# A change to a kernel

A Trainium2 kernel in Tile for eight cores. Each change is traced through the code before it is run; then its result is given, and at the end why.

## The inputs

From the reference program:

~~~python
kernel_name = 'mk_decoder_preln_d1_seqx_r8_98e815'
~~~

The reference program's inputs, by name, type and shape, before any split over the cores:

~~~text
x: bfloat16 [32, 128, 128]
ctx_1024: bfloat16 [32, 128, 128]
L0_attn_W_query: bfloat16 [128, 128]
L0_attn_W_key: bfloat16 [128, 128]
L0_attn_W_value: bfloat16 [128, 128]
L0_xattn_w_q: bfloat16 [128, 128]
L0_xattn_b_q: bfloat16 [128]
L0_xattn_w_k: bfloat16 [128, 128]
L0_xattn_b_k: bfloat16 [128]
L0_xattn_w_v: bfloat16 [128, 128]
L0_xattn_b_v: bfloat16 [128]
L0_xattn_w_o: bfloat16 [128, 128]
L0_xattn_b_o: bfloat16 [128]
L0_ffn_gate_w: bfloat16 [8, 128]
L0_ffn_w1: bfloat16 [8, 128, 512]
L0_ffn_b1: bfloat16 [8, 512]
L0_ffn_w2: bfloat16 [8, 512, 128]
L0_ffn_b2: bfloat16 [8, 128]
~~~

## The kernel

This version passes the check below. Parts that the changes do not touch are left out, as marked.

~~~python
import ml_dtypes
import numpy as np
from concourse import bass, mybir
from concourse.libnrt import PhysicalAddress, get_dma_mask_from_physical
from concourse.libnrt import logical_to_physical_core_id
BF = mybir.dt.bfloat16
F32 = mybir.dt.float32
I32 = mybir.dt.int32
ALU = mybir.AluOpType
ACT = mybir.ActivationFunctionType
AX = mybir.AxisListType
ENG = mybir.EngineType
P = 128
NB = 4
NE = 8
NF = 4
# ... lines 17 to 23 left out
def _consts():
    tok = np.arange(P)
    mask_kq = (tok[:, None] <= tok[None, :]).astype(np.float32)
    neg_qk = np.where(mask_kq.T > 0, 0.0, -1e9)
    hm = np.stack([((tok // 8) % 4 == r) for r in range(4)], axis=1).astype(np.float32)
    return np.concatenate([mask_kq, neg_qk, hm], axis=1).astype(ml_dtypes.bfloat16)
class Obj:
    pass
class Buf:
# ... lines 33 to 39 stand in the diff
        self.busy = busy or {}
        self.t0 = t0
    def op(self, eng, dur, fn, r=(), w=(), ready=0, mode="n", bias=0):
        i = len(self.ops)
        o = Obj()
        o.eng = eng if isinstance(eng, dict) else {eng: dur}
        o.fn, o.ready, o.mode, o.i, o.bias = fn, ready, mode, i, bias
        o.deps = set()
        o.bufs = {k for k in (*r, *w) if isinstance(k, Buf)}
        for k in o.bufs:
            k.left += 1
        for k in r:
            if k in self.last_w:
                o.deps.add(self.last_w[k])
        for k in w:
            if k in self.last_w:
                o.deps.add(self.last_w[k])
            o.deps |= self.readers.get(k, set())
        for k in w:
            self.last_w[k] = i
            self.readers[k] = set()
        for k in r:
            self.readers.setdefault(k, set()).add(i)
        o.deps.discard(i)
        self.ops.append(o)
        return i
# ... lines 66 to 72 left out
    def run(self, filler=None):
# ... lines 74 to 80 left out
        free = {e: self.t0 for e in "PADG"}
        slots = {k: [self.t0] * n for k, n in self.SLOTS.items()}
        mode = "n"
        left = {o.i for o in ops}
        waiting = {o.i: len(o.deps) for o in ops}
        ready = {o.i for o in ops if not o.deps}
        order = []
        while left:
            best = []
            for i in ready:
                o = ops[i]
                need = {}
                for bf in o.bufs:
                    if bf.slot is None:
                        need.setdefault(bf.kind, []).append(bf)
                tb = o.ready
                ok = True
                for k, v in need.items():
                    av = sorted(x for x in slots[k] if x is not None)
                    if len(av) < len(v):
                        ok = False
                        break
                    tb = max(tb, av[len(v) - 1])
                if not ok:
                    continue
                for e, dur in o.eng.items():
                    t = max(tb, free[e])
                    for d in o.deps:
                        t = max(t, ops[d].end + self.lat(ops[d].e, e))
                    dd = dur + (110 if e == "P" and o.mode != mode else 0)
                    best.append((t, t + dd, o.prio, i, e, dd))
            assert best, "no operation can run"
            mine = {}
            for c in best:
                if c[3] not in mine or c[1] < mine[c[3]][1]:
                    mine[c[3]] = c
            first = min(mine.values(), key=lambda c: (c[0], -c[2]))
            pick = first
            for c in mine.values():
                if c[4] == first[4] and c[2] > pick[2] and c[0] <= first[0] + 0.35 * first[5]:
                    pick = c
# ... lines 122 to 127 stand in the diff
            for bf in o.bufs:
                if bf.slot is None:
                    av = slots[bf.kind]
                    j = min((x, q) for q, x in enumerate(av) if x is not None)[1]
                    bf.slot, av[j] = j, None
                bf.left -= 1
                if bf.left == 0:
                    slots[bf.kind][bf.slot] = end + 150
            order.append(o)
            left.discard(i)
            ready.discard(i)
            for u in users[i]:
# ... lines 140 to 151 stand in the diff
    nc = tc.nc
    out = outs[0]
    bfc_d = nc.inline_tensor(_consts(), name="bfc")
    with (
        tc.sbuf_pool(name="const", bufs=1) as cp,
        tc.sbuf_pool(name="work", bufs=1) as wp,
        tc.psum_pool(name="psM", bufs=1) as pM,
    ):
        nc.scalar.preload_act_table_set("natural_log_exp_and_others")
        ident = cp.tile([P, P], BF, name="ident")
        nc.gpsimd.memset(ident[:], 0.0)
        nc.gpsimd.affine_select(
            out=ident[:], in_=ident[:], compare_op=ALU.not_equal, fill=1.0, base=0, pattern=[[-1, P]], channel_multiplier=1
        )
        ident = ident[:]
        x = cp.tile([P, NB, P], BF, name="x")
        ctx = cp.tile([P, NB, P], BF, name="ctx")
        xd = ins["x"].rearrange("b t d -> t b d")
        cd = ins["ctx_1024"].rearrange("b t d -> t b d")
        W = {}
        def ldw(eng, n):
            W[n] = cp.tile([P, P], BF, name=n)
            eng.dma_start(out=W[n][:], in_=ins[n][:, :])
        bfc = cp.tile([P, 2 * P + 4], BF, name="bfcs")
        cols = cp.tile([P, 2], BF, name="cols")
        gw = cp.tile([NE, P], BF, name="gw")
        b2 = cp.tile([NE, P], BF, name="b2")
        bo = cp.tile([1, P], BF, name="bo")
        nc.sync.dma_start(out=x[:, 0:1], in_=xd[:, 0:1])
        ldw(nc.scalar, "L0_attn_W_query")
# ... lines 182 to 195 left out
        mask = bfc[:, 0:P]
        neg = bfc[:, P : 2 * P]
        hm = bfc[:, 2 * P :]
# ... lines 199 to 201 left out
        w2 = cp.tile([P, NE, NF, P], BF, name="w2")
        w1d = ins["L0_ffn_w1"]
        def ldw1(e):
            nc.sync.dma_start(out=w1r[:, e : e + 2], in_=w1d[e : e + 2].rearrange("e d f -> d e f"))
            nc.sync.dma_start(out=w1l[:, e : e + 2], in_=w1d[e : e + 2, P - 1, :].unsqueeze(0).broadcast_to([P, 2, NF * P]))
        def ldw2(e):
            nc.sync.dma_start(out=w2[:, e : e + 4], in_=ins["L0_ffn_w2"][e : e + 4].rearrange("e (p a) h -> p e a h", a=NF))
# ... lines 209 to 215 left out
        dz = cp.tile([P, P], BF, name="dz")
        nc.vector.memset(dz[:], 0.0)
        ones = cp.tile([1, P], BF, name="ones")
        nc.vector.memset(ones[:], 1.0)
        onec = cp.tile([P, 1], BF, name="onec")
        nc.vector.memset(onec[:], 1.0)
        epst = cp.tile([P, 1], F32, name="epst")
        nc.vector.memset(epst[:], EPS)
        V1 = wp.tile([P, NB, P + 1], BF, name="V1")
        nc.vector.memset(V1[:, :, P:], 1.0)
        Vx = wp.tile([P, NB, 16, 9], BF, name="Vx")
        nc.vector.memset(Vx[:, :, :, 8:], 1.0)
        xn3 = wp.tile([P, NB, P], BF, name="xn3")
        nc.vector.memset(xn3[:, :, P - 1 :], 1.0)
        Rall = wp.tile([P, NB, 17], F32, name="Rall")
        xnT = wp.tile([P, NB, P], BF, name="xnT")
        G = wp.tile([P, NB, P], BF, name="G")
        x1 = wp.tile([P, NB, P], F32, name="x1")
        x2 = wp.tile([P, NB, P], F32, name="x2")
        QT = wp.tile([P, NB, P], BF, name="QT")
# ... lines 236 to 246 stand in the diff
        gwT = cp.tile([P, NE], BF, name="gwT")
        gwf = cp.tile([NE, 1], F32, name="gwf")
        gw2 = cp.tile([NE, P], BF, name="gw2")
        NR = NB * 17
        t1 = wp.tile([P, NR], F32, name="t1")
# ... lines 252 to 271 stand in the diff
            else:
                nc.vector.tensor_copy(o, i)
        CP128 = {"A": 158, "D": 131}
# ... lines 275 to 288 stand in the diff
        E_ = per("E", [16, P], BF)
        PT_ = per("PT", [16, P], BF)
        On_ = per("On", [16, 8], BF)
        OT_ = per("OT", [P], BF)
        t8_ = per("t8", [8], F32)
        nm_ = per("nm", [1], F32)
        ex_ = per("ex", [NE], F32)
        sm_ = per("sm", [1], F32)
        rr_ = per("rr", [1], F32)
        gg_ = per("gg", [NE], F32)
# ... lines 299 to 330 stand in the diff
                lambda e: nc.tensor.matmul(ap(m2)[:, :P], lhsT=xnT[:, b], rhs=W["L0_attn_W_value"][:], start=True, stop=True),
                r=[K("xnT")],
                w=[m2],
# ... lines 334 to 343 stand in the diff
            pl.op(
                "D",
                263,
                lambda e: nc.vector.scalar_tensor_tensor(out=x1[:, b], in0=ap(m4)[:, 0:P], scalar=r16, in1=xb, op0=ALU.mult, op1=ALU.add),
# ... lines 348 to 356 stand in the diff
                lambda e: nc.tensor.matmul(ap(m5)[:, :P], lhsT=W["L0_xattn_w_q"][:], rhs=xn2T_[b], start=True, stop=True),
                r=[K("xn2T")],
                w=[m5],
                ready=5400,
            )
            def qt(e):
                if e == "A":
                    nc.scalar.activation(QT[:, b], ap(m5)[:, :P], ACT.Identity, bias=bq8[:], scale=float(8**-0.5))
                else:
                    nc.vector.tensor_scalar(out=QT[:, b], in0=ap(m5)[:, :P], scalar1=float(8**-0.5), scalar2=bq8[:], op0=ALU.mult, op1=ALU.add)
# ... lines 367 to 376 stand in the diff
                        for r in range(4):
                            nc.tensor.matmul(
                                ap(sb[i])[:, r * P : (r + 1) * P],
                                lhsT=KTm[32 * j : 32 * j + 32, b, r],
                                rhs=QT[32 * j : 32 * j + 32, b],
# ... lines 382 to 388 stand in the diff
                    pl.op(
                        "A",
                        478,
                        lambda e, Ej=Ej, s=sb[i]: nc.scalar.activation(Ej.rearrange("p h q -> p (h q)"), ap(s), ACT.Exp),
# ... lines 393 to 434 stand in the diff
            pl.op("D", 69, lambda e: nc.vector.tensor_scalar(out=nm, in0=t8[:, 0:1], scalar1=-1.0, scalar2=None, op0=ALU.mult), r=[K("t8")], w=[K("nm")])
            pl.op(
                "A",
                244,
                lambda e: nc.scalar.activation(ex, ap(m)[:, :NE], ACT.Exp, bias=nm, scale=1.0, accum_out=sm),
                r=[m, K("nm")],
                w=[K("ex"), K("sm")],
            )
            pl.op("D", 75, lambda e: nc.vector.reciprocal(rr, sm), r=[K("sm")], w=[K("rr")])
            pl.op(
                "D",
                133,
                lambda e: nc.vector.scalar_tensor_tensor(out=gg, in0=ap(m)[:, :NE], scalar=t8[:, 1:2], in1=ex, op0=ALU.is_ge, op1=ALU.mult),
                r=[m, K("t8"), K("ex")],
# ... lines 449 to 458 stand in the diff
            K = lambda n: (n, b)
# ... lines 460 to 466 stand in the diff
                    for a in range(NF):
                        nc.tensor.matmul(ap(hp)[:, a * P : (a + 1) * P], lhsT=wv[:, a], rhs=xn3T[:, b], start=True, stop=True)
                pl.op("P", 4 * 68, f1, r=[K("xn3T"), ("w1", e_)], w=[hp])
                def relu(e, hp=hp, hT=hT):
                    hf = hT.rearrange("p a t -> p (a t)")
                    if e == "A":
                        nc.scalar.activation(hf, ap(hp), ACT.Relu)
                    else:
# ... lines 475 to 500 stand in the diff
                        lambda e, tk=tk: nc.gpsimd.tensor_tensor(out=tm[:, 0], in0=tm[:, 0], in1=tk, op=ALU.add),
# ... lines 502 to 529 stand in the diff
            pl.op("A", 158, lambda e: nc.scalar.activation(BT[:], ap(m)[:, :P], ACT.Copy, scale=float(P**-0.5)), r=[m], w=["BT"], bias=2000)
# ... lines 531 to 540 stand in the diff
                    lambda e, b=b, m=m: nc.tensor.matmul(ap(m)[:, :P], lhsT=W["L0_xattn_w_k"][:], rhs=ctxT[:, b], start=True, stop=True),
                    r=[K("ctxT")],
                    w=[m],
# ... lines 544 to 560 stand in the diff
                    lambda e, b=b, m2=m2: nc.tensor.matmul(ap(m2)[:, :P], lhsT=ctxT[:, b], rhs=W["L0_xattn_w_v"][:], start=True, stop=True),
                    r=[K("ctxT")],
                    w=[m2],
                )
# ... lines 565 to 573 stand in the diff
            pl.op("P", 2 * mm(P), bop, w=[m], ready=8000)
            pl.op("D", 198, lambda e: nc.vector.tensor_copy(bo2[:], ap(m)[0:1, :P]), r=[m], w=["bo2"])
            pl.op("D", 69, lambda e: nc.vector.tensor_copy(gwf[:], gw[:, P - 1 : P]), w=["gwf"], ready=8000)
# ... lines 577 to 585 stand in the diff
                    "G",
                    1105,
                    lambda e, e_=e_: nc.gpsimd.tensor_tensor(out=w1[: P - 1, e_], in0=w1r[: P - 1, e_], in1=w1l[: P - 1, e_], op=ALU.subtract),
                    w=[("w1", e_)],
                    ready=arr[e_ // 2],
                    bias=3000 - 300 * e_,
                )
        def plan_check(pl):
            Rf = Rall[:].rearrange("p b c -> p (b c)")
            rk = [("rx", b) for b in range(NB)] + [("R16", b) for b in range(NB)]
            pl.op("D", 110, lambda e: nc.vector.tensor_scalar(out=t1[:], in0=Rf, scalar1=LO, scalar2=None, op0=ALU.is_ge), r=rk, w=["t1"])
            pl.op(
                "D", 140, lambda e: nc.vector.scalar_tensor_tensor(out=t2[:], in0=Rf, scalar=HI, in1=t1[:], op0=ALU.is_le, op1=ALU.mult), r=rk + ["t1"], w=["t2"]
            )
            def red(e):
# ... lines 601 to 607 stand in the diff
        with tc.manual_schedule(engines=ALL):
            pl = Plan()
            plan_weights(pl)
            plan_ctx(pl)
            plan_small(pl)
            for b in range(NB):
                plan_attn(pl, b)
            for b in range(NB):
                plan_xattn(pl, b)
            for b in range(NB):
                plan_gates(pl, b)
            plan_check(pl)
            for b in PRE:
                plan_ffn(pl, b)
            pl.run(fill)
        okv = nc.values_load(oki[0:1, 0:1], min_val=0, max_val=P * NR)
        def exact(br):
            sb = {}
            for n, src in {"x": x, "xnT": xnT, "G": G, "V1": V1, "Vx": Vx, "KTm": KTm}.items():
                t = wp.tile([P] + list(src.shape[2:]), BF, name="s" + n)
                nc.vector.tensor_copy(t[:].unsqueeze(1), src[:, bass.ds(br, 1)])
                sb[n] = t
            def tile_(n, shape, dt):
                return wp.tile(shape, dt, name="z" + n)
            def ln(src, dst, n=P):
                st, mv, rs = tile_("st", [P, 6], F32), tile_("mv", [P, 2], F32), tile_("rs", [P, 1], F32)
                nc.vector.bn_stats(out=st[:], in_=src)
                nc.vector.bn_aggr(out=mv[:], in_=st[:])
                nc.scalar.activation(rs[:], mv[:, 1:2], ACT.Ln, bias=epst[:], scale=1.0)
# ... lines 637 to 645 stand in the diff
            nc.vector.tensor_reduce(out=m[:], in_=S0[:, :P], axis=AX.X, op=ALU.max, negate=True)
            nc.scalar.activation(Pt[:], S0[:, :P], ACT.Exp, bias=m[:], scale=1.0)
            tr(P1[:], Pt[:])
            nc.tensor.matmul(S0[:, : P + 1], lhsT=P1[:], rhs=sb["V1"][:], start=True, stop=True)
            r1 = tile_("r1", [P, 17], F32)
            x1s, x2s = tile_("x1", [P, P], F32), tile_("x2", [P, P], F32)
            nc.vector.reciprocal(r1[:, 16:17], S0[:, P : P + 1])
            nc.vector.scalar_tensor_tensor(out=x1s[:], in0=S0[:, 0:P], scalar=r1[:, 16:17], in1=sb["x"][:], op0=ALU.mult, op1=ALU.add)
            xns, xTs, QTs = tile_("xn", [P, P], BF), tile_("xT", [P, P], BF), tile_("QT", [P, P], BF)
            ln(x1s, xns)
# ... lines 656 to 664 stand in the diff
                        S0[:, r * P : (r + 1) * P], lhsT=QTs[32 * j : 32 * j + 32], rhs=sb["KTm"][32 * j : 32 * j + 32, r], start=True, stop=True
                    )
                nc.vector.tensor_tensor(out=Ss[:], in0=S0[:].rearrange("p (r k) -> p r k", r=4), in1=neg.unsqueeze(1).broadcast_to([P, 4, P]), op=ALU.add)
                nc.vector.tensor_reduce(out=mx[:], in_=Ss[:], axis=AX.X, op=ALU.max)
# ... lines 669 to 676 stand in the diff
            On, OT = tile_("On", [P, 16, 8], BF), tile_("OT", [P, P], BF)
            nc.vector.tensor_tensor(out=On[:], in0=O[:, :, 0:8], in1=r1[:, 0:16].unsqueeze(2).broadcast_to([P, 16, 8]), op=ALU.mult)
            tr(OT[:], On[:].rearrange("p h d -> p (h d)"))
            nc.tensor.matmul(S0[:, :P], lhsT=OT[:], rhs=W["L0_xattn_w_o"][:], start=True, stop=False)
            nc.tensor.matmul(S0[:, :P], lhsT=ones[:], rhs=bo2[:], start=False, stop=True)
            nc.vector.tensor_tensor(out=x2s[:], in0=S0[:, :P], in1=x1s[:], op=ALU.add)
            xn3s, xn3Ts = tile_("xn3", [P, P], BF), tile_("xn3T", [P, P], BF)
# ... lines 684 to 686 left out
            t8, ex, sm, gs = tile_("t8", [P, 8], F32), tile_("ex", [P, NE], F32), tile_("sm", [P, 1], F32), tile_("g", [P, NE], BF)
            nc.tensor.matmul(S0[:, :NE], lhsT=xn3Ts[:], rhs=gwT[:], start=True, stop=True)
            nc.vector.max(out=t8[:], in_=S0[:, :NE])
            nc.vector.tensor_scalar(out=m[:], in0=t8[:, 0:1], scalar1=-1.0, scalar2=None, op0=ALU.mult)
            nc.scalar.activation(ex[:], S0[:, :NE], ACT.Exp, bias=m[:], scale=1.0, accum_out=sm[:])
            nc.vector.reciprocal(sm[:], sm[:])
            nc.vector.scalar_tensor_tensor(out=ex[:], in0=S0[:, :NE], scalar=t8[:, 1:2], in1=ex[:], op0=ALU.is_ge, op1=ALU.mult)
            nc.vector.tensor_scalar(out=gs[:], in0=ex[:], scalar1=sm[:], scalar2=None, op0=ALU.mult)
            gTs = wp.tile([NE, P], BF, name="zgT")
            tr(gTs[:], gs[:])
            nc.tensor.matmul(S0[:, :P], lhsT=gTs[:], rhs=b2[:], start=True, stop=True)
# ... lines 698 to 703 stand in the diff
            w1e = wp.tile([P, NF * P], BF, name="w1e")
            w2e = wp.tile([P, NF, P], BF, name="w2e")
            ge = wp.tile([P, NPRE], F32, name="ge")
            nc.vector.tensor_copy(w1e[:].unsqueeze(1), w1[:, bass.ds(er, 1)])
            nc.vector.tensor_copy(w2e[:].unsqueeze(1), w2[:, bass.ds(er, 1)])
            nc.vector.tensor_copy(ge[:].unsqueeze(2), g[:, 0:NPRE, bass.ds(er, 1)])
# ... lines 710 to 719 stand in the diff
            tmp = wp.tile([P, NPRE, P], F32, name="tmpx")
            nc.vector.tensor_tensor(out=tmp[:], in0=yp, in1=ge[:].unsqueeze(2).broadcast_to([P, NPRE, P]), op=ALU.mult)
            nc.vector.tensor_tensor(out=acc, in0=acc, in1=tmp[:], op=ALU.add)
        with tc.If(okv != P * NR, preferred_fallthrough_block=False):
            with tc.For_i(0, NB) as br:
                exact(br)
            accx = wp.tile([P, NPRE, P], F32, name="accx")
            nc.vector.tensor_copy(accx[:], base[:, 0:NPRE])
            with tc.For_i(0, NE) as er:
                ffn_exact(er, accx[:])
            nc.vector.tensor_copy(ob[:, 0:NPRE], accx[:])
        recv = cp.tile([P, 8, NB, P], BF, name="recv")
        def send(cc, sem, b0, b1):
            nc.sync.dma_start(out=out[b0:b1].rearrange("b t d -> t b d"), in_=ob[:, b0:b1])
            for arm in tc.SwitchCoreId([ENG.Pool, ENG.SP]):
# ... lines 735 to 742 left out
                    for b in range(b0, b1):
                        nc.sync.dma_start(out=out[4:32].rearrange("(r b) t d -> t r b d", r=7)[:, :, b], in_=recv[:, 1:8, b])
                else:
                    pa_ = PhysicalAddress.from_phys(phys[0] % 128, node_id=arm.node_id_4)
                    cc.remote_dma(recv[:, rank, b0:b1], ob[:, b0:b1], remote_sem=sem, pid=pa_.pnc, routing_id=pa_.rid, dma_engine_mask=masks[rank])
        with tc.collective(replica_groups=[list(range(8))], shared_outs=[recv[:]], sems=1 + len(POST)) as cc:
            send(cc, cc.sems[0], 0, NPRE)
# ... lines 750 to 755 stand in the diff
~~~

## The check

Each version is built for the chip and then run in the instruction-level simulator with its race detector on. The run must end, and the outputs must be finite and agree with the reference within bounds. A version can fail by a data race, a semaphore race, a deadlock, NaN or inf, wrong values, a read of memory that it has not written, or a refusal by the build. The simulator fills memory that was never written with NaN and refuses most reads of bytes that still belong to an earlier tile. Tile gives a tile its slot at its first write; tiles of one tag take their slots in the order in which the code first writes them, while other ready work may be reordered; a deadlock over slots is found when the kernel is built. The race detector takes semaphore waits and drains, with what follows from them, as order. Queue order serves between TensorE's matmuls and transposes, except in the row-tile case below; on another engine it does not order a compute instruction's write after an earlier compute instruction's read, whatever the distance. It also counts as data races, when nothing orders them, two engines on one PSUM bank and 32-partition quadrant, reads included; two matmuls from different row tiles of one tiling mode into one bank and quadrant; and two Pool instructions in which different Q7 cores both read or both write the same 16 partitions, the cores being counted from each operand's start partition. A wait on an engine's compute instruction covers its earlier compute instructions. Most reads of SBUF or PSUM bytes last written under another tensor's name are refused, padding included.

## Change 1, to the kernel above

~~~diff
--- before.py
+++ after.py
@@ -33,7 +33,7 @@
     def __init__(self, kind):
         self.kind, self.slot, self.left = kind, None, 0
 class Plan:
-    SLOTS = {"S": 4, "T": 8, "M": 4, "Y": 2}
+    SLOTS = {"B": 8}
     def __init__(self, busy=None, t0=0.0):
         self.ops = []
         self.last_w, self.readers = {}, {}
@@ -122,6 +122,12 @@
             t, end, _, i, e, dd = pick
             o = ops[i]
             o.e, o.start, o.end = e, t, end
+            o.fill = []
+            if e == "P" and filler is not None and t - free[e] > 160:
+                av = [(x, q) for q, x in enumerate(slots["B"]) if x is not None and x < free[e] + 50]
+                if av:
+                    n = int((t - free[e] - 50) / (110 if t < 4300 else 62))
+                    o.fill.append((min(av)[1], t, min(n, 60)))
             free[e] = end
             if e == "P":
                 mode = o.mode
@@ -140,12 +146,10 @@
                 waiting[u] -= 1
                 if waiting[u] == 0:
                     ready.add(u)
-        pe_end = self.t0
         for o in order:
             if o.e == "P":
-                if filler is not None and o.start - pe_end > 160:
-                    filler(pe_end, o.start)
-                pe_end = max(pe_end, o.end)
+                for b, t, n in o.fill:
+                    filler(b, n)
             o.fn(o.e)
         return max(free.values())
 def kernel(tc, ins, outs):
@@ -236,11 +240,13 @@
         KTm = wp.tile([P, NB, 4, P], BF, name="KTm")
         xn3T = wp.tile([P, NB, P], BF, name="xn3T")
         g = wp.tile([P, NB, NE], BF, name="g")
+        gf = wp.tile([P, NB, NE], F32, name="gf")
         base = wp.tile([P, NB, P], F32, name="base")
         ob = wp.tile([P, NB, P], BF, name="ob")
         BT = cp.tile([P, P], BF, name="BT")
         wqkT = cp.tile([P, 2 * P], BF, name="wqkT")
         bq8 = cp.tile([P, 1], F32, name="bq8")
+        hmf = cp.tile([P, 4], F32, name="hmf")
         ctxT = cp.tile([P, NB, P], BF, name="ctxT")
         KT = cp.tile([P, NB, P], BF, name="KT")
         bo2 = cp.tile([1, P], BF, name="bo2")
@@ -252,20 +258,11 @@
         t2 = wp.tile([P, NR], F32, name="t2")
         cnt = wp.tile([P, 1], BF, name="cnt")
         oki = wp.tile([1, 1], I32, name="oki")
-        tbank = pM.tile([P, 8, P], BF, name="tbank")
-        mbank = [pM.tile([P, 512], F32, name=f"mbank{i}") for i in range(2)]
-        ybank = pM.tile([P, 2, 2, P], F32, name="ybank")
-        obank = [mbank[i][:, 260:404] for i in range(2)]
-        sbank = [pM.tile([P, 512], F32, name=f"sbank{i}") for i in range(4)]
-        dbank = mbank[1][:, 404:508]
+        banks = [pM.tile([P, 512], F32, name=f"bank{i}") for i in range(8)]
         def ap(bf):
-            if bf.kind == "T":
-                return tbank[:, bf.slot]
-            if bf.kind == "M":
-                return mbank[bf.slot % 2][:, bf.slot // 2 * 130 : bf.slot // 2 * 130 + 130]
-            if bf.kind == "Y":
-                return ybank[:, bf.slot]
-            return sbank[bf.slot][:]
+            return banks[bf.slot][:]
+        def apb(bf):
+            return banks[bf.slot][:, : P // 2].bitcast(BF)
         def copy(e, o, i):
             if e == "A":
                 nc.scalar.copy(o, i)
@@ -275,14 +272,15 @@
         CPF128 = {"A": 158, "D": 198}
         def mm(n):
             return 27 + 0.53 * n
-        def fill(t_from, t_to):
-            n = int((t_to - t_from - 40) / (110 if t_to < 4300 else 62))
-            for _ in range(min(n, 60)):
-                nc.tensor.matmul(dbank, lhsT=dz[:], rhs=dz[:, :104], start=True, stop=True)
+        def fill(b, n):
+            for _ in range(n):
+                nc.tensor.matmul(banks[b][:, :P], lhsT=dz[:], rhs=dz[:], start=True, stop=True)
         def per(name, shape, dt):
             t = wp.tile([P, NB] + shape, dt, name=name)
             return [t[:, b] for b in range(NB)]
-        st_, mv_, rs_ = per("st", [3, 6], F32), per("mv", [3, 2], F32), per("rs", [3], F32)
+        st_ = per("st", [3, 6], F32)
+        mv_ = wp.tile([P, NB, 3, 2], F32, name="mv")
+        rs_ = wp.tile([P, NB, 3], F32, name="rs")
         xn_ = per("xn", [2, P], BF)
         xn2T_ = per("xn2T", [P], BF)
         P1_ = per("P1", [P], BF)
@@ -299,32 +297,45 @@
         gT_ = wp.tile([NE, NB, P], BF, name="gT")
         hT_ = per("hT", [NE, NF, P], BF)
         tm_ = per("tm", [4, 2, P], F32)
-        def layernorm(pl, b, k, src, dst, rk, wk, n=P, ready=0, cost=256):
-            st, mv, rs = st_[b][:, k], mv_[b][:, k], rs_[b][:, k : k + 1]
-            pl.op("D", 202, lambda e: nc.vector.bn_stats(out=st, in_=src), r=[rk], w=[("st", b, k)], ready=ready)
-            pl.op("D", 75, lambda e: nc.vector.bn_aggr(out=mv, in_=st), r=[("st", b, k)], w=[("mv", b, k)])
-            pl.op("A", 188, lambda e: nc.scalar.activation(rs, mv[:, 1:2], ACT.Ln, bias=epst[:], scale=1.0), r=[("mv", b, k)], w=[("rs", b, k)])
-            pl.op("A", 94, lambda e: nc.scalar.activation(rs, rs, ACT.Exp, scale=-0.5), r=[("rs", b, k)], w=[("rs", b, k)])
-            pl.op(
-                "D",
-                cost,
-                lambda e: nc.vector.tensor_scalar(out=dst[:, 0:n], in0=src[:, 0:n], scalar1=mv[:, 0:1], scalar2=rs, op0=ALU.subtract, op1=ALU.mult),
-                r=[rk, ("mv", b, k), ("rs", b, k)],
-                w=[wk],
-            )
+        def layernorm(pl, bs, k, src, dst, rk, wk, n=P, ready=0, cost=256):
+            nb = len(bs)
+            for b in bs:
+                pl.op("D", 202, lambda e, b=b: nc.vector.bn_stats(out=st_[b][:, k], in_=src[:, b]), r=[(rk, b)], w=[("st", b, k)], ready=ready)
+            for b in bs:
+                pl.op("D", 75, lambda e, b=b: nc.vector.bn_aggr(out=mv_[:, b, k], in_=st_[b][:, k]), r=[("st", b, k)], w=[("mv", b, k)])
+            mvs = [("mv", b, k) for b in bs]
+            rss = [("rs", b, k) for b in bs]
+            rs = rs_[:, bs[0] : bs[-1] + 1, k]
+            pl.op("A", 188, lambda e: nc.scalar.activation(rs, mv_[:, bs[0] : bs[-1] + 1, k, 1], ACT.Ln, bias=epst[:], scale=1.0), r=mvs, w=rss)
+            pl.op("A", 94, lambda e: nc.scalar.activation(rs, rs, ACT.Exp, scale=-0.5), r=rss, w=rss)
+            for b in bs:
+                pl.op(
+                    "D",
+                    cost,
+                    lambda e, b=b: nc.vector.tensor_scalar(
+                        out=dst(b)[:, 0:n],
+                        in0=src[:, b, 0:n],
+                        scalar1=mv_[:, b, k, 0:1],
+                        scalar2=rs_[:, b, k : k + 1],
+                        op0=ALU.subtract,
+                        op1=ALU.mult,
+                    ),
+                    r=[(rk, b), ("mv", b, k), ("rs", b, k)],
+                    w=[(wk, b)],
+                )
         def transpose1(pl, dst, src, rk, wk):
-            t = Buf("T")
-            pl.op("P", mm(P), lambda e: nc.tensor.transpose(ap(t), src, ident), r=[rk, "ident"], w=[t])
-            pl.op(CP128, 0, lambda e: copy(e, dst, ap(t)), r=[t], w=[wk])
+            t = Buf("B")
+            pl.op("P", mm(P), lambda e: nc.tensor.transpose(apb(t), src, ident), r=[rk, "ident"], w=[t])
+            pl.op(CP128, 0, lambda e: copy(e, dst, apb(t)), r=[t], w=[wk])
         def plan_attn(pl, b):
             K = lambda n: (n, b)
             xb = x[:, b]
-            layernorm(pl, b, 0, xb, xn_[b][:, 0], K("x"), K("xn"), ready=2070 if b == 0 else 3650, cost=223)
+            if b < 2:
+                layernorm(pl, [0] if b == 0 else [1, 2, 3], 0, x, lambda b: xn_[b][:, 0], "x", "xn", ready=2070 if b == 0 else 3650, cost=223)
             transpose1(pl, xnT[:, b], xn_[b][:, 0], K("xn"), K("xnT"))
-            m = Buf("M")
+            m, m2 = Buf("B"), Buf("B")
             pl.op("P", mm(P), lambda e: nc.tensor.matmul(ap(m)[:, :P], lhsT=BT[:], rhs=xnT[:, b], start=True, stop=True), r=[K("xnT"), "BT"], w=[m])
             pl.op(CPF128, 0, lambda e: copy(e, G[:, b], ap(m)[:, :P]), r=[m], w=[K("G")])
-            m2 = Buf("M")
             pl.op(
                 "P",
                 mm(P),
@@ -334,10 +345,10 @@
                 ready=3900,
             )
             pl.op(CPF128, 0, lambda e: copy(e, V1[:, b, 0:P], ap(m2)[:, :P]), r=[m2], w=[K("V1")])
-            m3 = Buf("M")
+            m3 = Buf("B")
             pl.op("P", mm(P), lambda e: nc.tensor.matmul(ap(m3)[:, :P], lhsT=G[:, b], rhs=xnT[:, b], start=True, stop=True), r=[K("G"), K("xnT")], w=[m3])
             pl.op("A", 158, lambda e: nc.scalar.activation(P1_[b], ap(m3)[:, :P], ACT.Exp), r=[m3], w=[K("P1")])
-            m4 = Buf("M")
+            m4 = Buf("B")
             pl.op("P", mm(P), lambda e: nc.tensor.matmul(ap(m4)[:, : P + 1], lhsT=P1_[b], rhs=V1[:, b], start=True, stop=True), r=[K("P1"), K("V1")], w=[m4])
             r16 = Rall[:, b, 16:17]
             pl.op("D", 77, lambda e: nc.vector.reciprocal(r16, ap(m4)[:, P : P + 1]), r=[m4], w=[K("R16")])
@@ -348,9 +359,9 @@
                 r=[m4, K("R16"), K("x")],
                 w=[K("x1")],
             )
-            layernorm(pl, b, 1, x1[:, b], xn_[b][:, 1], K("x1"), K("xn2"))
+            layernorm(pl, [b], 1, x1, lambda b: xn_[b][:, 1], "x1", "xn2")
             transpose1(pl, xn2T_[b], xn_[b][:, 1], K("xn2"), K("xn2T"))
-            m5 = Buf("M")
+            m5 = Buf("B")
             pl.op(
                 "P",
                 mm(P),
@@ -367,10 +378,11 @@
             pl.op({"A": 251, "D": 260}, 0, qt, r=[m5, "bq8"], w=[K("QT")])
         def plan_xattn(pl, b):
             K = lambda n: (n, b)
-            Ov = obank[b % 2].rearrange("p (h d) -> p h d", h=16)
-            OK = ("O", b % 2)
+            OK = Buf("B")
+            def Ov():
+                return ap(OK)[:, : 16 * 9].rearrange("p (h d) -> p h d", h=16)
             for jj in range(2):
-                sb = [Buf("S"), Buf("S")]
+                sb = [Buf("B"), Buf("B")]
                 def qk(e, jj=jj, sb=sb):
                     for i in range(2):
                         j = 2 * jj + i
@@ -382,7 +394,7 @@
                                 start=True,
                                 stop=True,
                             )
-                pl.op("P", 8 * 68, qk, r=[K("QT"), K("KTm")], w=sb, mode="q")
+                pl.op("P", 8 * 68, qk, r=[K("QT")] + [("KTm", r) for r in range(4)], w=sb, mode="q")
                 for i in range(2):
                     j = 2 * jj + i
                     Ej, Pj = E_[b][:, 4 * j : 4 * j + 4], PT_[b][:, 4 * j : 4 * j + 4]
@@ -393,42 +405,42 @@
                         r=[sb[i]],
                         w=[K(("E", j))],
                     )
-                    pl.op(
-                        "D",
-                        335,
-                        lambda e, Ej=Ej, Pj=Pj: nc.vector.tensor_tensor(out=Pj, in0=Ej, in1=mask.unsqueeze(1).broadcast_to([P, 4, P]), op=ALU.mult),
-                        r=[K(("E", j))],
-                        w=[K(("PT", j))],
-                        ready=5200,
-                    )
+                    def msk(e, Ej=Ej, Pj=Pj):
+                        if e == "D":
+                            nc.vector.tensor_tensor(out=Pj, in0=Ej, in1=mask.unsqueeze(1).broadcast_to([P, 4, P]), op=ALU.mult)
+                        else:
+                            nc.gpsimd.affine_select(
+                                out=Pj, in_=Ej, compare_op=ALU.is_ge, fill=0.0, base=0, pattern=[[0, 4], [1, P]], channel_multiplier=-1
+                            )
+                    pl.op({"D": 335, "G": 560}, 0, msk, r=[K(("E", j))], w=[K(("PT", j))], ready=5200)
             def pv(e, j):
                 for h in range(4 * j, 4 * j + 4):
-                    nc.tensor.matmul(Ov[:, h], lhsT=PT_[b][:, h], rhs=Vx[:, b, h], start=True, stop=True)
+                    nc.tensor.matmul(Ov()[:, h], lhsT=PT_[b][:, h], rhs=Vx[:, b, h], start=True, stop=True)
             for j in range(4):
                 pl.op("P", 110, lambda e, j=j: pv(e, j), r=[K(("PT", j)), K("Vx")] + ([OK] if j else []), w=[OK] if j == 0 else [K(("Oj", j))])
             rx = Rall[:, b, 0:16]
             ojs = [K(("Oj", j)) for j in range(1, 4)]
-            pl.op("D", 90, lambda e: nc.vector.reciprocal(rx, Ov[:, :, 8]), r=[OK] + ojs, w=[K("rx")])
+            pl.op("D", 90, lambda e: nc.vector.reciprocal(rx, Ov()[:, :, 8]), r=[OK] + ojs, w=[K("rx")])
             On = On_[b]
             pl.op(
                 "D",
                 202,
-                lambda e: nc.vector.tensor_tensor(out=On, in0=Ov[:, :, 0:8], in1=rx.unsqueeze(2).broadcast_to([P, 16, 8]), op=ALU.mult),
+                lambda e: nc.vector.tensor_tensor(out=On, in0=Ov()[:, :, 0:8], in1=rx.unsqueeze(2).broadcast_to([P, 16, 8]), op=ALU.mult),
                 r=[OK, K("rx")] + ojs,
                 w=[K("On")],
             )
             transpose1(pl, OT_[b], On.rearrange("p h d -> p (h d)"), K("On"), K("OT"))
-            m = Buf("M")
+            m = Buf("B")
             def wo(e):
                 nc.tensor.matmul(ap(m)[:, :P], lhsT=OT_[b], rhs=W["L0_xattn_w_o"][:], start=True, stop=False)
                 nc.tensor.matmul(ap(m)[:, :P], lhsT=ones[:], rhs=bo2[:], start=False, stop=True)
             pl.op("P", 2 * mm(P), wo, r=[K("OT"), "bo2"], w=[m], ready=5700)
             pl.op("D", 202, lambda e: nc.vector.tensor_tensor(out=x2[:, b], in0=ap(m)[:, :P], in1=x1[:, b], op=ALU.add), r=[m, K("x1")], w=[K("x2")])
-            layernorm(pl, b, 2, x2[:, b], xn3[:, b], K("x2"), K("xn3"), n=P - 1)
+            layernorm(pl, [b], 2, x2, lambda b: xn3[:, b], "x2", "xn3", n=P - 1)
             transpose1(pl, xn3T[:, b], xn3[:, b], K("xn3"), K("xn3T"))
         def plan_gates(pl, b):
             K = lambda n: (n, b)
-            m = Buf("M")
+            m = Buf("B")
             t8, nm, ex, sm, rr, gg = t8_[b], nm_[b], ex_[b], sm_[b], rr_[b], gg_[b]
             pl.op("P", 40, lambda e: nc.tensor.matmul(ap(m)[:, :NE], lhsT=xn3T[:, b], rhs=gwT[:], start=True, stop=True), r=[K("xn3T"), "gwT"], w=[m])
             pl.op("D", 77, lambda e: nc.vector.max(out=t8, in_=ap(m)[:, :NE]), r=[m], w=[K("t8")])
@@ -449,10 +461,11 @@
                 w=[K("gg")],
             )
             pl.op("D", 130, lambda e: nc.vector.tensor_scalar(out=g[:, b], in0=gg, scalar1=rr, scalar2=None, op0=ALU.mult), r=[K("gg"), K("rr")], w=[K("g")])
-            t = Buf("T")
-            pl.op("P", mm(P), lambda e: nc.tensor.transpose(ap(t)[:NE], g[:, b], ident), r=[K("g")], w=[t])
-            pl.op(CP128, 0, lambda e: copy(e, gT_[:, b], ap(t)[:NE]), r=[t], w=[K("gT")])
-            m2 = Buf("M")
+            pl.op("G", 110, lambda e: nc.gpsimd.tensor_copy(gf[:, b], g[:, b]), r=[K("g")], w=[K("gf")])
+            t = Buf("B")
+            pl.op("P", mm(P), lambda e: nc.tensor.transpose(apb(t)[:NE], g[:, b], ident), r=[K("g")], w=[t])
+            pl.op(CP128, 0, lambda e: copy(e, gT_[:, b], apb(t)[:NE]), r=[t], w=[K("gT")])
+            m2 = Buf("B")
             pl.op("P", mm(P), lambda e: nc.tensor.matmul(ap(m2)[:, :P], lhsT=gT_[:, b], rhs=b2[:], start=True, stop=True), r=[K("gT")], w=[m2])
             pl.op("D", 202, lambda e: nc.vector.tensor_tensor(out=base[:, b], in0=ap(m2)[:, :P], in1=x2[:, b], op=ALU.add), r=[m2, K("x2")], w=[K("base")])
         def plan_ffn(pl, b, last=False):
@@ -460,7 +473,7 @@
             tm = tm_[b]
             y = None
             for e_ in range(NE):
-                hp = Buf("S")
+                hp = Buf("B")
                 wv = w1[:, e_].rearrange("p (m a) -> p a m", a=NF)
                 hT = hT_[b][:, e_]
                 def f1(e, hp=hp, wv=wv):
@@ -475,26 +488,48 @@
                         nc.vector.tensor_scalar(out=hf, in0=ap(hp), scalar1=0.0, scalar2=None, op0=ALU.max)
                 pl.op({"A": 478, "D": 598}, 0, relu, r=[hp], w=[K(("hT", e_))])
                 k = e_ // 2
-                if e_ % 2 == 0:
-                    y = Buf("Y")
-                def f2(e, y=y, hT=hT, e_=e_):
+                if last or e_ % 2 == 0:
+                    y = Buf("B")
+                yo = 0 if last else e_ % 2 * P
+                def f2(e, y=y, hT=hT, e_=e_, yo=yo):
                     for a in range(NF):
-                        nc.tensor.matmul(ap(y)[:, e_ % 2], lhsT=hT[:, a], rhs=w2[:, e_, a], start=(a == 0), stop=(a == NF - 1))
+                        nc.tensor.matmul(ap(y)[:, yo : yo + P], lhsT=hT[:, a], rhs=w2[:, e_, a], start=(a == 0), stop=(a == NF - 1))
                 pl.op("P", 4 * 68, f2, r=[K(("hT", e_)), ("w2", e_ // 4)], w=[y])
+                if last:
+                    dst = ob[:, b] if e_ == NE - 1 else tm[:, 0, 0]
+                    acc = base[:, b] if e_ == 0 else tm[:, 0, 0]
+                    pl.op(
+                        "D",
+                        263,
+                        lambda e, y=y, e_=e_, dst=dst, acc=acc: nc.vector.scalar_tensor_tensor(
+                            out=dst, in0=ap(y)[:, :P], scalar=gf[:, b, e_ : e_ + 1], in1=acc, op0=ALU.mult, op1=ALU.add
+                        ),
+                        r=[y, K("gf"), K("base"), K(("tm", 0))],
+                        w=[K(("tm", 0))] if e_ < NE - 1 else [K("ob")],
+                    )
+                    continue
                 if e_ % 2 == 0:
                     continue
                 gv = g[:, b, e_ - 1 : e_ + 1].unsqueeze(2).broadcast_to([P, 2, P])
                 tk = tm[:, k]
-                pl.op("D", 335, lambda e, tk=tk, y=y, gv=gv: nc.vector.tensor_tensor(out=tk, in0=ap(y), in1=gv, op=ALU.mult), r=[y, K("g")], w=[K(("tm", k))])
+                pl.op(
+                    "D",
+                    335,
+                    lambda e, tk=tk, y=y, gv=gv: nc.vector.tensor_tensor(
+                        out=tk, in0=ap(y)[:, : 2 * P].rearrange("p (u d) -> p u d", u=2), in1=gv, op=ALU.mult
+                    ),
+                    r=[y, K("g")],
+                    w=[K(("tm", k))],
+                )
                 if k == 0:
                     pl.op(
-                        {"G": 409, "D": 202},
-                        0,
-                        lambda e: (nc.gpsimd if e == "G" else nc.vector).tensor_tensor(out=tm[:, 0, 0], in0=tm[:, 0, 0], in1=base[:, b], op=ALU.add),
+                        "G",
+                        409,
+                        lambda e: nc.gpsimd.tensor_tensor(out=tm[:, 0, 0], in0=tm[:, 0, 0], in1=base[:, b], op=ALU.add),
                         r=[K("base"), K(("tm", 0))],
                         w=[K(("tm", 0))],
                     )
-                elif k < 3:
+                else:
                     pl.op(
                         "G",
                         679,
@@ -502,28 +537,20 @@
                         r=[K(("tm", 0)), K(("tm", k))],
                         w=[K(("tm", 0))],
                     )
-                else:
-                    pl.op(
-                        "D",
-                        335,
-                        lambda e, tk=tk: nc.vector.tensor_tensor(out=tk, in0=tm[:, 0], in1=tk, op=ALU.add),
-                        r=[K(("tm", 0)), K(("tm", k))],
-                        w=[K(("tm", k))],
-                    )
-                    pl.op(
-                        "D",
-                        202,
-                        lambda e, tk=tk: nc.vector.tensor_tensor(out=ob[:, b], in0=tk[:, 0], in1=tk[:, 1], op=ALU.add),
-                        r=[K(("tm", k))],
-                        w=[K("ob")],
-                    )
+            pl.op(
+                "G",
+                409,
+                lambda e: nc.gpsimd.tensor_tensor(out=ob[:, b], in0=tm[:, 0, 0], in1=tm[:, 0, 1], op=ALU.add),
+                r=[K(("tm", 0))],
+                w=[K("ob")],
+            )
         def plan_weights(pl):
-            t, t_ = Buf("T"), Buf("T")
-            pl.op("P", mm(P), lambda e: nc.tensor.transpose(ap(t), W["L0_attn_W_query"][:], ident), r=["ident"], w=[t], ready=2600, bias=2000)
-            pl.op("P", mm(P), lambda e: nc.tensor.transpose(ap(t_), W["L0_attn_W_key"][:], ident), r=["ident"], w=[t_], ready=2830, bias=2000)
-            pl.op(CP128, 0, lambda e: copy(e, wqkT[:, :P], ap(t)), r=[t], w=["wqT"], bias=2000)
-            pl.op(CP128, 0, lambda e: copy(e, wqkT[:, P:], ap(t_)), r=[t_], w=["wkT"], bias=2000)
-            m = Buf("M")
+            t, t_ = Buf("B"), Buf("B")
+            pl.op("P", mm(P), lambda e: nc.tensor.transpose(apb(t), W["L0_attn_W_query"][:], ident), r=["ident"], w=[t], ready=2600, bias=2000)
+            pl.op("P", mm(P), lambda e: nc.tensor.transpose(apb(t_), W["L0_attn_W_key"][:], ident), r=["ident"], w=[t_], ready=2830, bias=2000)
+            pl.op(CP128, 0, lambda e: copy(e, wqkT[:, :P], apb(t)), r=[t], w=["wqT"], bias=2000)
+            pl.op(CP128, 0, lambda e: copy(e, wqkT[:, P:], apb(t_)), r=[t_], w=["wkT"], bias=2000)
+            m = Buf("B")
             pl.op(
                 "P", mm(P), lambda e: nc.tensor.matmul(ap(m)[:, :P], lhsT=wqkT[:, :P], rhs=wqkT[:, P:], start=True, stop=True), r=["wqT", "wkT"], w=[m], bias=2000
             )
@@ -531,10 +558,10 @@
         def plan_ctx(pl):
             for b in range(NB):
                 K = lambda n, b=b: (n, b)
-                t = Buf("T")
-                pl.op("P", mm(P), lambda e, b=b, t=t: nc.tensor.transpose(ap(t), ctx[:, b], ident), r=["ident"], w=[t], ready=4800)
-                pl.op(CP128, 0, lambda e, b=b, t=t: copy(e, ctxT[:, b], ap(t)), r=[t], w=[K("ctxT")])
-                m = Buf("M")
+                t = Buf("B")
+                pl.op("P", mm(P), lambda e, b=b, t=t: nc.tensor.transpose(apb(t), ctx[:, b], ident), r=["ident"], w=[t], ready=4800)
+                pl.op(CP128, 0, lambda e, b=b, t=t: copy(e, ctxT[:, b], apb(t)), r=[t], w=[K("ctxT")])
+                m = Buf("B")
                 pl.op(
                     "P",
                     mm(P),
@@ -544,17 +571,7 @@
                     ready=5000,
                 )
                 pl.op(CPF128, 0, lambda e, b=b, m=m: copy(e, KT[:, b], ap(m)[:, :P]), r=[m], w=[K("KT")])
-                pl.op(
-                    "D",
-                    335,
-                    lambda e, b=b: nc.vector.tensor_tensor(
-                        out=KTm[:, b], in0=KT[:, b].unsqueeze(1).broadcast_to([P, 4, P]), in1=hm.unsqueeze(2).broadcast_to([P, 4, P]), op=ALU.mult
-                    ),
-                    r=[K("KT")],
-                    w=[K("KTm")],
-                    ready=5200,
-                )
-                m2 = Buf("M")
+                m2 = Buf("B")
                 pl.op(
                     "P",
                     mm(P),
@@ -565,9 +582,18 @@
                 pl.op(
                     CPF128, 0, lambda e, b=b, m2=m2: copy(e, Vx[:, b, :, 0:8], ap(m2)[:, :P].rearrange("p (h d) -> p h d", h=16)), r=[m2], w=[K("Vx")]
                 )
+            pl.op("D", 71, lambda e: nc.vector.tensor_copy(hmf[:], hm), w=["hmf"], ready=5300)
+            for r in range(4):
+                pl.op(
+                    "D",
+                    263,
+                    lambda e, r=r: nc.vector.tensor_scalar(out=KTm[:, :, r], in0=KT[:], scalar1=hmf[:, r : r + 1], scalar2=None, op0=ALU.mult),
+                    r=["hmf"] + [("KT", b) for b in range(NB)],
+                    w=[("KTm", r)],
+                )
         def plan_small(pl):
             pl.op("D", 69, lambda e: nc.vector.tensor_scalar(out=bq8[:], in0=cols[:, 0:1], scalar1=float(8**-0.5), scalar2=None, op0=ALU.mult), w=["bq8"], ready=6000)
-            m = Buf("M")
+            m = Buf("B")
             def bop(e):
                 nc.tensor.matmul(ap(m)[0:1, :P], lhsT=cols[:, 1:2], rhs=W["L0_xattn_w_o"][:], start=True, stop=False)
                 nc.tensor.matmul(ap(m)[0:1, :P], lhsT=ones[0:1, 0:1], rhs=bo[:], start=False, stop=True)
@@ -577,9 +603,9 @@
             pl.op(
                 "D", 163, lambda e: nc.vector.tensor_scalar(out=gw2[:], in0=gw[:], scalar1=gwf[:], scalar2=None, op0=ALU.subtract), r=["gwf"], w=["gw2"]
             )
-            t = Buf("T")
-            pl.op("P", 30, lambda e: nc.tensor.transpose(ap(t)[:, :NE], gw2[:], ident[:NE, :NE]), r=["gw2"], w=[t])
-            pl.op("D", 69, lambda e: nc.vector.tensor_copy(gwT[:], ap(t)[:, :NE]), r=[t], w=["gwT"])
+            t = Buf("B")
+            pl.op("P", 30, lambda e: nc.tensor.transpose(apb(t)[:, :NE], gw2[:], ident[:NE, :NE]), r=["gw2"], w=[t])
+            pl.op("D", 69, lambda e: nc.vector.tensor_copy(gwT[:], apb(t)[:, :NE]), r=[t], w=["gwT"])
             arr = {0: 7800, 1: 9500, 2: 12800, 3: 14500}
             for e_ in range(NE):
                 pl.op(
@@ -601,7 +627,7 @@
                 with nc.allow_low_precision("counts up to 68 are exact in bf16"):
                     nc.vector.tensor_reduce(out=cnt[:], in_=t2[:], axis=AX.X, op=ALU.add)
             pl.op("D", 140, red, r=["t2"], w=["cnt"])
-            m = Buf("M")
+            m = Buf("B")
             pl.op("P", 30, lambda e: nc.tensor.matmul(ap(m)[0:1, 0:1], lhsT=cnt[:], rhs=onec[:], start=True, stop=True), r=["cnt"], w=[m])
             pl.op("D", 69, lambda e: nc.vector.tensor_copy(oki[:], ap(m)[0:1, 0:1]), r=[m], w=["oki"])
         ALL = {ENG.PE, ENG.Activation, ENG.DVE, ENG.Pool}
@@ -637,9 +663,10 @@
                 nc.scalar.activation(rs[:], rs[:], ACT.Exp, scale=-0.5)
                 nc.vector.tensor_scalar(out=dst[:, 0:n], in0=src[:, 0:n], scalar1=mv[:, 0:1], scalar2=rs[:], op0=ALU.subtract, op1=ALU.mult)
             def tr(dst, src):
-                nc.tensor.transpose(tbank[: src.shape[1], 0], src, ident)
-                nc.vector.tensor_copy(dst, tbank[: src.shape[1], 0])
-            S0 = sbank[0]
+                tb = banks[2][: src.shape[1], : P // 2].bitcast(BF)
+                nc.tensor.transpose(tb, src, ident)
+                nc.vector.tensor_copy(dst, tb)
+            S0 = banks[0]
             nc.tensor.matmul(S0[:, :P], lhsT=sb["xnT"][:], rhs=sb["G"][:], start=True, stop=True)
             m = tile_("m1", [P, 1], F32)
             Pt, P1 = tile_("Pt", [P, P], BF), tile_("P1", [P, P], BF)
@@ -656,9 +683,10 @@
             tr(xTs[:], xns[:])
             nc.tensor.matmul(S0[:, :P], lhsT=W["L0_xattn_w_q"][:], rhs=xTs[:], start=True, stop=True)
             nc.scalar.activation(QTs[:], S0[:, :P], ACT.Identity, bias=bq8[:], scale=float(8**-0.5))
-            O = sbank[1][:, :144].rearrange("p (h d) -> p h d", h=16)
+            O = banks[1][:, :144].rearrange("p (h d) -> p h d", h=16)
             PT = tile_("PT", [P, 4, P], BF)
             Ss, Px, mx = tile_("Ss", [P, 4, P], F32), tile_("Px", [P, 4, P], BF), tile_("mx", [P, 4], F32)
+            tb4 = banks[3][:, : 2 * P].bitcast(BF).rearrange("p (r q) -> p r q", r=4)
             for j in range(4):
                 for r in range(4):
                     nc.tensor.matmul(
@@ -669,8 +697,8 @@
                 nc.vector.tensor_tensor(out=Ss[:], in0=Ss[:], in1=mx[:].unsqueeze(2).broadcast_to([P, 4, P]), op=ALU.subtract)
                 nc.scalar.activation(Px[:], Ss[:], ACT.Exp)
                 for r in range(4):
-                    nc.tensor.transpose(tbank[:, r], Px[:, r], ident)
-                nc.vector.tensor_copy(PT[:], tbank[:, 0:4])
+                    nc.tensor.transpose(tb4[:, r], Px[:, r], ident)
+                nc.vector.tensor_copy(PT[:], tb4)
                 for r in range(4):
                     nc.tensor.matmul(O[:, 4 * j + r], lhsT=PT[:, r], rhs=sb["Vx"][:, 4 * j + r], start=True, stop=True)
             nc.vector.reciprocal(r1[:, 0:16], O[:, :, 8])
@@ -698,6 +726,7 @@
             nc.vector.tensor_tensor(out=x2s[:], in0=S0[:, :P], in1=x2s[:], op=ALU.add)
             nc.vector.tensor_copy(xn3T[:, bass.ds(br, 1)], xn3Ts[:].unsqueeze(1))
             nc.vector.tensor_copy(g[:, bass.ds(br, 1)], gs[:].unsqueeze(1))
+            nc.vector.tensor_copy(gf[:, bass.ds(br, 1)], gs[:].unsqueeze(1))
             nc.vector.tensor_copy(base[:, bass.ds(br, 1)], x2s[:].unsqueeze(1))
         NPRE = len(PRE)
         def ffn_exact(er, acc):
@@ -710,10 +739,10 @@
             hT = wp.tile([P, NF, NPRE * P], BF, name="shT")
             wv = w1e[:].rearrange("p (m a) -> p a m", a=NF)
             for a in range(NF):
-                hp = sbank[a]
+                hp = banks[a]
                 nc.tensor.matmul(hp[:, : NPRE * P], lhsT=wv[:, a], rhs=xn3T[:, 0:NPRE].rearrange("p b t -> p (b t)"), start=True, stop=True)
                 nc.scalar.activation(hT[:, a], hp[:, : NPRE * P], ACT.Relu)
-            yp = ybank[:].rearrange("p u v d -> p (u v) d")[:, :NPRE]
+            yp = banks[4][:].rearrange("p (u d) -> p u d", u=4)[:, :NPRE]
             for b in range(NPRE):
                 for a in range(NF):
                     nc.tensor.matmul(yp[:, b], lhsT=hT[:, a, b * P : (b + 1) * P], rhs=w2e[:, a], start=(a == 0), stop=(a == NF - 1))
@@ -750,6 +779,6 @@
             for i, b in enumerate(POST):
                 with tc.manual_schedule(engines=ALL):
                     pl = Plan(t0=50000)
-                    plan_ffn(pl, b)
+                    plan_ffn(pl, b, last=b == NB - 1)
                     pl.run()
                 send(cc, cc.sems[1 + i], b, b + 1)
~~~

### Trace

1. Hunks in order.
- `SLOTS = {"B": 8}` puts all PSUM buffers into one kind of eight slots.
- `run` records filler matmuls in `o.fill` against a free slot, and emits them before the PE operation.
- New tiles `gf` (F32 [P,4,8]) and `hmf` (F32 [P,4]). `banks` are eight [P,512] F32 PSUM tiles, with `ap` and `apb` as views.
- `fill(b, n)` writes `banks[b][:, :P]`. `mv_` and `rs_` become whole tiles.
- `layernorm` takes a batch list, and batches 1 to 3 share one Ln and one Exp.
- Transposes and attention buffers become `Buf("B")`. `OK` becomes a Buf.
- The mask may run on Pool through `affine_select`.
- Gates add a Pool copy into `gf`.
- `plan_ffn` gains a real `last` path, a Pool sum for k = 3, and a final Pool sum after the loop.
- `KTm` is built by four operations over r, using `hmf`.
- The exact path uses `banks[0..4]` and writes `gf`.
- The POST call passes `last=b == NB - 1`.

2. PSUM space. Eight tiles of 512 × 4 = 2048 bytes fill 8 × 2 KiB exactly. The removed tiles `tbank`, `mbank`, `ybank` and `sbank` leave no use behind in the printed lines. `apb` takes 64 fp32, bitcast to 128 bf16. Transpose inputs are BF, so the output dtype matches, and the unit-step even run suits the two-slot writes the Trainium skill describes in "PSUM — Partial Sum Buffer". SBUF grows by 128 + 16 bytes of payload, which is small. Closed.

3. Can the planner stop at `assert best`? Buffers that are held while their own later steps need new slots are `OK` (its pv steps 1 to 3 wait for `PT`, which needs `sb`) and an odd/even `y` (its second half waits for another `hp`). One batch holds at most one of these, because its FFN follows its `On`. That is at most 4 slots. The others (`m`, `t`, `sb`, `hp`) drain through operations that need no new slot: `hp` ends at `relu`, before `f2` asks for `y`. Four slots remain, and `qk` needs two. Closed.

4. Could a filler overwrite a live bank? `av` holds only entries with `x is not None`, and an entry returns only at `bf.left == 0`, when all users are already in `order`. A filler for an operation is chosen before that operation takes its slots and is emitted just before it. If both choose bank 2, the fill precedes the `start=True` matmul on the same PE queue. Earlier readers on ACT or DVE are ordered by the tracked dependencies on that tile. Closed.

5. Row tiles and accumulation. In `qk`, j = 0 and j = 1 go to `sb[0]` and `sb[1]`, distinct slots and so distinct banks. A bank reused for j = 2 passes through an ACT `Exp` read first. In a `y` bank, e_ = 0 writes columns 0:128 as a whole group of four, then e_ = 1 writes 128:256. The second `first_mm` clears bits but not data, and the first group is complete. `OK` takes 16 separate single matmuls in 144 columns. In gates, the readers of `m` are `max`, then `Exp` through `nm`, then the DVE product through `ex`, a chain. Closed.

6. Batched `layernorm`. For `bs = [1, 2, 3]`, k = 0, `rs` is `rs_[:, 1:4, 0]`, shape [P,3], and the input `mv_[:, 1:4, 0, 1]` is [P,3] too. All three `mv` keys are read, and `epst` is [P,1]. For b = 2 and 3, `if b < 2` skips the call, but `("xn", 2)` and `("xn", 3)` were written in b = 1's call, which is planned earlier. Each lambda made in a `for b in bs` loop binds `b=b`. Closed.

7. Mask on Pool. The value is 0·r + 1·q − k, kept where ≥ 0, so partition k ≤ q survives; this equals `mask_kq`. Operands are SBUF and start at partition 0. Every new Pool operation starts there as well, so no two Q7 cores meet on one 16-partition block. Closed.

8. `KTm`. `hmf` copies `hm` [P,4] first. Then r = 0..3 writes `KTm[:, :, r]` [P,4,128] from all of `KT` times `hmf[:, r:r+1]`. `qk` reads all four `("KTm", r)` keys. Values equal the former broadcast product. Closed.

9. `plan_ffn`, not last, b = 0. For k = 0, `tm[:, 0]` [P,2,128] is the product for experts 0 and 1, then `base` is added into `tm[:, 0, 0]`. For k = 1, 2, 3, `tm[:, 0]` takes `tk`. After the loop, `ob = tm[:, 0, 0] + tm[:, 0, 1]`. Both halves were written by the k = 0 product. Correct.

10. `plan_ffn`, last, b = 3. At e_ = 0: `y` is a new Buf, `yo = 0`, `acc = base[:, 3]`, `dst = tm[:, 0, 0]`. In the middle, e_ = 4: `tm[:, 0, 0]` plus gate times `y`, in place. At e_ = 7: `acc = tm[:, 0, 0]`, `dst = ob[:, 3]`. One PSUM input, F32 scalar from `gf`, legal. Each trip ends in `continue`, so the product into `tk` never runs.

Does the code after the loop still run? The added block `pl.op("G", 409, ... out=ob[:, b], in0=tm[:, 0, 0], in1=tm[:, 0, 1] ...)` stands at the indentation of the `for`, with no test of `last` and no return before it. The hunk is contiguous there, so no left-out line can guard it. A `continue` at e_ = 7 ends the loop normally and the block is planned.

11. Who writes `tm_[3][:, 0, 1]`? `tm_` comes from `per("tm", [4, 2, P], F32)`, one named tile with no memset printed, and the lines around its creation show none. Only `plan_ffn` with b = 3 touches this part. In the last path every write to `tm` is `tm[:, 0, 0]`. So 512 bytes per partition at index [3, 0, 1] are unwritten when Pool reads them. The membership of `PRE` and `POST` is in left-out lines. But `base[:, 0:NPRE]` and `send(cc, cc.sems[0], 0, NPRE)` make PRE the leading batches, and POST batches are sent one each after them, so b = 3 falls to POST and `last` is true there.

12. Ordering of that operation. It reads `("tm", 3)`-style key `K(("tm", 0))`, last written at e_ = 6, and writes `K("ob")`, last written at e_ = 7, so it follows the good result and overwrites it. Even had the bytes held zero, `ob[:, 3]` would lose expert 7. With the fill of unwritten memory, those bytes hold NaN.

13. Remaining places. In the exact path, `tr` uses `banks[2]`, `tb4` uses 256 fp32 of `banks[3]` as 512 bf16, `O` uses `banks[1]`, S0 `banks[0]`, `yp` `banks[4]`; no overlap in live use. `gf` gets `gs` beside `g`, so the scalar stays consistent. Closed.

14. Weighing. The only fault found is the unguarded final Pool sum in the last batch: it occurs on every schedule. The read of never-written `tm[:, 0, 1]` comes first. The forecast is a failure by a read of unwritten memory, with a NaN report as the nearest other naming.

Verdict before the run: it reads memory that it has not written, or goes out of bounds (chance of passing: 3 in 100).

### Result

The version read memory that it had not written, or went out of bounds.

~~~text
concourse.bass_interp.WorkerFailure: Worker process crashed during simulation: 1 (exit code 1), 2 (exit code 1)
Worker 1 raised RuntimeError: Attempt to read data for sbuf tensor tm_220 (id: 76) accessed memory that's uninitialized
(The other workers' errors are in this exception's `raised`, and on stderr.)
~~~

## Trying a fix

Steps 10 to 12 found this fault. The message's tensor `tm_220` is the tile that `per("tm", [4, 2, P], F32)` makes; the Pool sum after the expert loop reads its part [3, 0, 1], unwritten when `last` is true. The repair has to plan that sum only for batches that are not last.

~~~diff
--- before.py
+++ after.py
@@ -538,11 +538,12 @@
                         w=[K(("tm", 0))],
                     )
-            pl.op(
-                "G",
-                409,
-                lambda e: nc.gpsimd.tensor_tensor(out=ob[:, b], in0=tm[:, 0, 0], in1=tm[:, 0, 1], op=ALU.add),
-                r=[K(("tm", 0))],
-                w=[K("ob")],
-            )
+            if not last:
+                pl.op(
+                    "G",
+                    409,
+                    lambda e: nc.gpsimd.tensor_tensor(out=ob[:, b], in0=tm[:, 0, 0], in1=tm[:, 0, 1], op=ALU.add),
+                    r=[K(("tm", 0))],
+                    w=[K("ob")],
+                )
         def plan_weights(pl):
             t, t_ = Buf("B"), Buf("B")
~~~

With the guard, the last batch reads only `tm[:, 0, 0]`, written from expert 0 on, and `ob[:, 3]` keeps the expert 7 result. The other batches keep the Pool sum, whose two halves are written. No tile or bank is added. The remaining risk is a second fault that the crash hid, such as a race among the shared banks and filler matmuls or a value error in the new Pool paths; the trace found none, so a pass is likely. Chance of passing: 83 in 100.

The patched version passed the check.

The run confirms that skipping the final Pool sum where `last` is true removes the unwritten read, and that no second fault showed behind it; the patched version was not run on a chip. The patch cures the fault. It adds no order and gives up no part of the change, since the last batch already writes `ob[:, b]` at e_ = 7. The printed lines show no other place to mend.

## Why change 1 failed

The rule that decides the case, that a version can fail by a read of memory that it has not written, comes from the check and the message. Before the change `plan_ffn` did not use `last`: every batch took the product with `out=tk`, which wrote both halves of `tm[:, 0]` before a sum read them.

A chip would be harmed as well: `K("ob")` orders the stray sum after the e_ = 7 result, and it overwrites that result with a sum that lacks expert 7 and adds stale bytes (not run).

The trace in hindsight. The forecast before the first run was right, by the real cause. Steps 10 and 11 decided it.

Step 9 is loose where it says "For k = 1, 2, 3, `tm[:, 0]` takes `tk`": the code adds, `op=ALU.add`, and the step's conclusion holds.

Step 3 is false where it says that one batch holds at most one such buffer, and so is its bound of 4 slots. No key orders the `f2` of e_ = 2 after that of e_ = 1, so the dependencies let one batch hold up to four half-filled `y` buffers. In the last path a `y` also waits, through `("tm", 0)`, for the sums of the earlier experts, whose own `y` needs a slot. That `assert best` did not fire follows from the order that the planner chose, not from that count.

Step 11 inferred from `NPRE` and `send` that batch 3 is in `POST`, whose definition is left out. The runs agree with it: the patched version differs only where `last` is true, and it passed. That the first run reached simulation settles that the build accepts the slot plan of step 3. The patched version's pass covers the bank reuse, the fillers and the Pool mask in the simulator only.

To carry over. When a branch that ends every trip with `continue` is added to a loop, check whether the code after the loop still runs for that branch, and whether every element it reads was written there.
